# A change to a kernel

A Trainium2 kernel in raw Bass. Each change is traced through the code before it is run; then its result is given, and at the end why.

## The inputs

From the reference program:

~~~python
kernel_name = 'mk_perceiver_d1_seqx_r4_6a655e'
~~~

The reference program's inputs, by name, type and shape:

~~~text
x: float32 [32, 64, 256]
ctx_1024: float32 [32, 1601, 256]
L0_attn_Wr: float32 [256, 256]
L0_attn_Wk: float32 [256, 256]
L0_attn_Wv: float32 [256, 256]
L0_attn_Ww: float32 [256, 256]
L0_attn_Wo: float32 [256, 256]
L0_ffn_gate_w: float32 [8, 256]
L0_ffn_w1: float32 [8, 704, 256]
L0_ffn_w2: float32 [8, 256, 704]
L0_ffn_w3: float32 [8, 704, 256]
L0_ffn_sw1: float32 [704, 256]
L0_ffn_sw2: float32 [256, 704]
L0_ffn_sw3: float32 [704, 256]
~~~

## The kernel

This version passes the check below. Parts that the changes do not touch are left out, as marked.

~~~python
from contextlib import ExitStack
import numpy as np
# ... lines 3 to 8 stand in the diff
ACT = mybir.ActivationFunctionType
AX = mybir.AxisListType
P = 128
B, T, D = 32, 64, 256
N = 1601
KC = D // P
TILES = B * T // P
SEGS = 8
L = -(-N // SEGS)
GB = P // SEGS
GROUPS = B // GB
STEPS = T + SEGS - 1
SLOTS = STEPS + 1
W = L + 1
BIG = 1e30
QC = 2 * L
# ... lines 25 to 30 stand in the diff
CTILES = CH // P
E, HID = 8, 704
HH = HID // 2
HC3 = -(-HH // P)
CB = 4
# ... lines 36 to 42 stand in the diff
        self.sem, self.value = sem, value
class Lane:
    def __init__(self, engine, sem):
        self.engine, self.sem, self.count, self.seen = engine, sem, 0, {}
    def wait(self, *ticks):
        for t in ticks:
            if t is not None and self.seen.get(t.sem.name, 0) < t.value:
                self.seen[t.sem.name] = t.value
                self.engine.wait_ge(t.sem, t.value)
    def do(self, op, *waits):
        self.wait(*waits)
        self.count += 1
        op(self.engine).then_inc(self.sem, 1)
        return Tick(self.sem, self.count)
    def more(self, op, *waits):
        self.wait(*waits)
        op(self.engine)
class Slot:
    def __init__(self, sem):
        self.sem, self.count = sem, 0
    def dma(self, lane, out, in_, *waits):
        lane.wait(*waits)
        self.count += 16
        lane.engine.dma_start(out, in_).then_inc(self.sem, 16)
        return Tick(self.sem, self.count)
def bc(ap, n, at):
    ap = ap.unsqueeze(at)
    return ap.to_broadcast([n if k == at else s for k, s in enumerate(ap.shape)])
def interleave(main, other, each):
    for _ in main:
        for _ in range(each):
# ... lines 74 to 84 left out
def run(steps):
    for _ in steps:
        pass
def build(nc, x, ctx_nat, ctx_tr, wr_t, wk, wv_t, ww_t, wo_t, gate_t, w1_t, w3_t, w2_t, out):
    stack = ExitStack()
    with stack:
        sem = lambda name: stack.enter_context(nc.semaphore(name))
        psum = [stack.enter_context(nc.psum_tensor(f"bank{i}", [P, 512], F32)) for i in range(8)]
        pe, dve, act, pool, sp = (Lane(engine, sem(f"{n}_done")) for engine, n in (
            (nc.tensor, "pe"), (nc.vector, "dve"), (nc.scalar, "act"), (nc.gpsimd, "pool"), (nc.sync, "sp")))
        everyone = lambda: [Tick(l.sem, l.count) for l in (pe, dve, act, pool)]
        latents2 = nc.dram_tensor("latents2", (B * T, D), F32).ap()
        sorted_in = nc.dram_tensor("sorted_in", (MOE_TILES * P, D), F32).ap()
# ... lines 98 to 104 stand in the diff
            return nc.alloc_sbuf_tensor_at(name, [P] + list(free), dt, offset=at)
        def zone(size):
            at = cursor[0]
            cursor[0] += size + (-size) % 32
            return at
        ident = place("ident", [P])
        ones = place("ones", [P])
# ... lines 112 to 117 stand in the diff
        seg, shift_rows, tiny = place("seg", [1]), place("shift_rows", [1]), place("tiny", [1])
        first_big = place("first_big", [1])
        start = place("start", [1])
# ... lines 121 to 126 stand in the diff
        mv = place("mv", [TILES, 2])
        ln_a, ln_b, ln_c, ln_d = (place(f"ln_{c}", [TILES]) for c in "abcd")
        shifted, reach = place("shifted", [1]), place("reach", [1])
        rms, rms2 = place("rms", [CTILES]), place("rms2", [CTILES])
        lg, sc, top8 = place("lg", [CTILES, E]), place("sc", [CTILES, E]), place("top8", [CTILES, 8])
        idx, ssum, den = place("idx", [CTILES, 8], U32), place("ssum", [CTILES]), place("den", [CTILES])
        idxf = place("idxf", [CTILES, 2])
        weight = place("weight", [TILES, 2])
        chosen = place("chosen", [2, TILES, E])
        slot_f, slot_i = place("slot_f", [TILES, 2]), place("slot_i", [TILES, 2], U32)
# ... lines 137 to 143 stand in the diff
        W_UP, W_DN = 2 * KC * HID * 4, 2 * HC3 * D * 4
        end_at = nc.sbuf_usable_end // 32 * 32
        kept_at = end_at - (W_UP + W_DN + 2 * KC * CH * 4)
        def at(offset):
            cursor[0] = offset
        at(lat_at)
        latT = place("latT", [KC, B * T])
        table = []
        for g in range(GROUPS):
            at(table_at[g])
# ... lines 154 to 160 stand in the diff
        across = place("across", [CB, L])
        best = place("best", [L])
# ... lines 163 to 178 stand in the diff
        act_s = [place(f"act_s{i}", [HH]) for i in range(2)]
        hid = [place(f"hid{i}", [HH]) for i in range(2)]
        hidT = [place(f"hidT{i}", [HC3, P]) for i in range(2)]
        at(lat_at)
        xr = place("xr", [TILES, D])
        at(align_end)
        w_r, w_v, w_w, w_o, w_ks = (place(n, [KC, D]) for n in ("w_r", "w_v", "w_w", "w_o", "w_ks"))
        w_g = place("w_g", [KC, E])
        hT = place("hT", [KC, CH])
# ... lines 188 to 207 left out
        back = [place(f"back{i}", [D]) for i in range((kept_at - cursor[0]) // (D * 4))]
# ... lines 209 to 213 left out
        reset, prod = place("reset", [E, TILES]), place("prod", [TILES, E])
# ... lines 215 to 222 left out
        c_rowP = iota(rowP[:, :], [[P, CT]], 1, 1)
# ... lines 224 to 236 left out
        c_zeros = pool.do(lambda e: e.memset(zeros[:, :], 0.0))
        c_ones = dve.do(lambda e: e.memset(ones[:, :], 1.0))
        c_tiny = dve.do(lambda e: e.memset(tiny[:, :], 1e-30))
        t0 = dve.do(lambda e: e.tensor_single_scalar(seg_i[:, :], lane_i[:, :], SEGS - 1, ALU.bitwise_and), c_lane)
        c_seg = dve.do(lambda e: e.tensor_copy(seg[:, :], seg_i[:, :]), t0)
        c_first = dve.do(lambda e: e.tensor_scalar(first_big[:, :], seg[:, :], 0.0, BIG, ALU.is_equal, ALU.mult), c_seg)
        c_start = dve.do(lambda e: e.tensor_scalar(start[:, :], seg[:, :], 0.0, BIG, ALU.is_gt, ALU.mult), c_seg)
# ... lines 244 to 249 stand in the diff
        def layer_norm(src_, dst, n, *ready):
            for t in range(n):
                s = dve.do(lambda e: e.bn_stats(stats[:, t % 4, :], src_[:, t, :]), *ready)
                last = dve.do(lambda e: e.bn_aggr(mv[:, t, :], stats[:, t % 4, :]), s)
            v, r, a, c, d = mv[:, 0:n, 1], ln_a[:, 0:n], ln_b[:, 0:n], ln_c[:, 0:n], ln_d[:, 0:n]
            k = dve.do(lambda e: e.tensor_scalar(a, v, EPS_LN, None, ALU.add), last)
            k1 = act.do(lambda e: e.activation(r, a, ACT.Sqrt), k)
            k2 = dve.do(lambda e: e.reciprocal(c, r), k1)
            k3 = dve.do(lambda e: e.tensor_tensor(d, r, r, ALU.mult), k1)
            k4 = dve.do(lambda e: e.tensor_tensor(d, a, d, ALU.subtract), k3)
            k5 = dve.do(lambda e: e.scalar_tensor_tensor(d, d, 0.5, c, ALU.mult, ALU.mult), k4, k2)
            k6 = dve.do(lambda e: e.tensor_tensor(r, r, d, ALU.add), k5)
            k7 = dve.do(lambda e: e.reciprocal(c, r), k6)
            dve.wait(k7)
            for t in range(n):
                last = dve.do(lambda e: e.tensor_scalar(dst[:, t, :], src_[:, t, :], mv[:, t, 0:1], ln_c[:, t:t + 1],
                                                        ALU.subtract, ALU.mult))
            return last
        def transpose_pair(src_, t, dst, scale, bank, *ready):
            pe.wait(bank_free[bank], c_ident, *ready)
            for k in range(KC):
                for j in range(2):
                    tick = pe.do(lambda e: e.transpose(psum[bank][:, (2 * k + j) * P:(2 * k + j + 1) * P],
                                                       src_[:, t + j, k * P:(k + 1) * P], ident[:, :]))
            bank_free[bank] = act.do(lambda e: e.activation(dst, psum[bank][:, :].rearrange("p (k n) -> p k n", k=KC),
# ... lines 275 to 298 stand in the diff
                return
            pair, half = divmod(n, 2)
            c0, c1 = half * HC, min(N, (half + 1) * HC)
            for b in range(2):
                ctxT_got[n] = ctxT_in[n % 2].dma(
                    sp, ctxT[n % 2][:, b, :, 0:c1 - c0],
                    ctx_tr[2 * pair + b].rearrange("(k p) i -> p k i", p=P)[:, :, c0:c1], *ctxT_free[n % 2])
        def clear_table(g, *ready):
            tb = table[g]
            pool.do(lambda e: e.memset(tb[:, 0:SEGS, :], BIG), *ready)
            pool.do(lambda e: e.memset(tb[:, T + 1:SLOTS, :], BIG))
            pool.do(lambda e: e.memset(tb[:, SEGS:T + 1, 1 + N - (SEGS - 1) * L:W], BIG))
            return pool.do(lambda e: e.memset(tb[:, SEGS:T + 1, 0:1], BIG))
        def unit_rows(u):
            return min(N, (u % QUARTERS + 1) * QC) - u % QUARTERS * QC
# ... lines 314 to 360 stand in the diff
                    m = min(L, nq - s * L)
                    sg = 2 * q + s
                    part = (2 * pair + b) % GB * SEGS + sg
                    dist_sent[i] = dist_out[i].dma(
                        sp, table[g][part:part + 1, 1 + sg:1 + sg + T, 1:1 + m],
                        dist[i][b * T:(b + 1) * T, s * L:s * L + m], done, cleared)
# ... lines 367 to 380 stand in the diff
        shift_free, code_free, min_free = [None], [None], [None, None]
        path_ready = {}
# ... lines 383 to 389 stand in the diff
                a, c = above[:, 0:n, :], across[:, 0:n, :]
                side = pool.do(lambda e: e.tensor_tensor(c, left, diag, ALU.subtract), *ready, code_free[0])
# ... lines 392 to 401 stand in the diff
            halo = scan_done = None
            filler = iter(())
            for step in range(STEPS):
                prev, cur = tb[:, step, :], tb[:, step + 1, :]
                cm = col_min[step // CB % 2][:, step % CB, :]
                m = dve.do(lambda e: e.tensor_tensor(cm, prev[:, 1:W], prev[:, 0:L], ALU.min), halo, scan_done,
                           min_free[step // CB % 2])
                next(filler, None)
                first = start[:, 0:1] if step == 0 else cur[:, 0:1]
                scan_done = dve.do(lambda e: e.tensor_tensor_scan(cur[:, 1:W], cm, cur[:, 1:W], first, ALU.min, ALU.add), m)
# ... lines 412 to 426 left out
            t_old = dve.do(lambda e: e.memset(th[:, STEPS:SLOTS], float(N)), code_free[0])
            for step in range(STEPS - 1, -1, -1):
                code, old, new = tb[:, step, 1:W], th[:, step + 1:step + 2], th[:, step:step + 1]
                a = dve.do(lambda e: e.scalar_tensor_tensor(best[:, :], row1[:, :], old, code, ALU.is_le, ALU.mult), t_old)
                s = dve.do(lambda e: e.stream_shuffle(shifted[:, 0:1], old, upwards), shift_free[0], t_old)
                r = dve.do(lambda e: e.tensor_reduce(reach[:, 0:1], best[:, :], AX.X, ALU.max), a)
                t_old = dve.do(lambda e: e.scalar_tensor_tensor(new, shifted[:, 0:1], not_last[:, 0:1], reach[:, 0:1],
                                                                ALU.mult, ALU.max), s, r)
                shift_free[0] = t_old
                if step >= T:
# ... lines 437 to 496 stand in the diff
        rec_in = Slot(sem("rec_in"))
        def load_recurrence():
            for tile_, source in ((w_k, wk), (w_r, wr_t), (w_v, wv_t), (w_w, ww_t), (w_o, wo_t), (w_g, gate_t)):
                got = rec_in.dma(sp, tile_[:, :, :], source.rearrange("(k p) n -> p k n", p=P), *distances_done)
            for k in range(KC):
                pe.wait(got, c_blocks, bank_free[3 + k])
                for oc in range(KC):
                    tick = pe.do(lambda e: e.matmul(psum[3 + k][:, oc * P:(oc + 1) * P], w_k[:, oc, k * P:(k + 1) * P],
                                                    blocks[:, :], start=True, stop=True))
                bank_free[3 + k] = act.do(lambda e: e.activation(w_ks[:, k, :], psum[3 + k][:, 0:D], ACT.Copy), tick, got)
            return bank_free[3 + KC - 1]
        latents2_out = Slot(sem("latents2_out"))
# ... lines 509 to 511 left out
        def recurrence(c):
            t0 = c * CTILES
            free = chunk_end[c - 1]
# ... lines 515 to 520 left out
            def project(w, oc, bank):
                pe.wait(bank_free[bank], hT_done, recurrence_ready)
# ... lines 523 to 546 left out
            pe.wait(m2_done, bank_free[2])
# ... lines 548 to 552 left out
            r1 = bank_free[2] = dve.do(lambda e: e.tensor_scalar(rms[:, :], psum[2][:, 0:CTILES], 1.0 / D, EPS_RMS,
                                                                 ALU.mult, ALU.add), tick)
            r2 = act.do(lambda e: e.activation(rms2[:, :], rms[:, :], ACT.Sqrt), r1)
            r3 = dve.do(lambda e: e.reciprocal(rms[:, :], rms2[:, :]), r2)
            yield
            for t in range(CTILES):
                bank = 4 + t % 2
                pe.wait(bank_free[bank], m_done)
# ... lines 561 to 575 left out
            pe.wait(h2_done, bank_free[2])
# ... lines 577 to 597 left out
            dve.do(lambda e: e.tensor_tensor(weight[:, t0:t0 + CTILES, :], top8[:, :, 0:2], bc(den[:, :], 2, 2), ALU.mult), g11)
            for k in range(2):
                gate_done = dve.do(lambda e: e.tensor_tensor(
                    chosen[:, k, t0:t0 + CTILES, :], bc(expert_io[:, :], CTILES, 1),
                    idxf[:, :, k:k + 1].to_broadcast([P, CTILES, E]), ALU.is_equal), g9, c_expert)
            chunk_end[c] = [mix_read, squares_read, gate_done, h2_done]
            yield
        w_in = {}
        src_in = [Slot(sem(f"src_in{i}")) for i in range(3)]
        y_out = [Slot(sem(f"y_out{i}")) for i in range(2)]
# ... lines 608 to 615 stand in the diff
                                              src_free[k % 3])
        def experts(units):
            state = {}
            def prepare(j):
                kind, t = units[j]
                if kind == "shared":
                    state[j] = dict(x=lambda k: h2T[t // CTILES % 2][:, k, t % CTILES * P:(t % CTILES + 1) * P],
                                    ready=[h2T_ready[t // CTILES], shared_ready],
# ... lines 624 to 626 left out
                pe.wait(loaded[t], bank_free[5], c_ident)
# ... lines 628 to 634 left out
                pe.wait(experts_known)
# ... lines 636 to 639 left out
            def up(h):
                j, half = divmod(h, 2)
                s, i = state[j], h % 2
                for m in range(2):
                    bank = 2 * i + m
                    pe.wait(bank_free[bank], *s["ready"])
                    for k in range(KC):
                        tick = pe.do(lambda e: e.matmul(psum[bank][:, 0:HH], s["x"](k), s["up"](m, k, half * HH),
                                                        start=(k == 0), stop=(k == KC - 1)))
                    if m == 0:
                        bank_free[bank] = silu = act.do(lambda e: e.activation(act_s[i][:, :], psum[bank][:, 0:HH], ACT.Silu),
                                                        tick, act_free[i])
                if half:
                    if units[j][0] == "shared":
# ... lines 654 to 665 stand in the diff
                hid_free[i] = tick
                full = HH // P
                a = act.do(lambda e: e.activation(hidT[i][:, 0:full, :], psum[4][:, 0:full * P].rearrange(
                    "p (c n) -> p c n", c=full), ACT.Copy), tick, hidT_free[i])
                r = HH - full * P
                d = dve.do(lambda e: e.tensor_copy(hidT[i][0:r, full, :], psum[4][0:r, full * P:(full + 1) * P]), tick,
                           hidT_free[i], a)
                bank_free[4] = d
                s[("T", half)] = [a, d]
            def down_(h):
                j, half = divmod(h, 2)
                s, i = state[j], h % 2
                kind, t = units[j]
                bank = 6 + j % 2
                pe.wait(*s[("T", half)])
                if half == 0:
                    pe.wait(bank_free[bank])
                for c in range(HC3):
                    r = min(P, HH - c * P)
                    tick = pe.do(lambda e: e.matmul(psum[bank][:, 0:D], hidT[i][0:r, c, :], s["dn"](r, half * HC3 + c),
                                                    start=(half == 0 and c == 0), stop=(half == 1 and c == HC3 - 1)))
                hidT_free[i] = tick
# ... lines 688 to 694 stand in the diff
                    bank_free[bank] = done_ = dve.do(lambda e: e.tensor_copy(y_sb[y][:, :], psum[bank][:, 0:D]), tick,
                                                     y_sent[y], *routed_ready)
                    y_sent[y] = y_out[y].dma(sp, sorted_out[t * P:(t + 1) * P, :], y_sb[y][:, :], done_)
                del state[j]
            n = 2 * len(units)
            prepare(0)
            for h in range(n + 2):
                if h < n:
                    up(h)
                if h % 2 == 0 and h // 2 + 1 < len(units):
# ... lines 705 to 709 left out
                yield
        def load_weights(slot, up_tile, dn_tile, n, *ready, parts=("up", "dn")):
            if "up" in parts:
                for m, source in enumerate((w1_t, w3_t)):
                    tick = slot.dma(sp, up_tile[:, m, :, :], source[n].rearrange("(k p) n -> p k n", p=P), *ready)
            if "dn" in parts:
                full = HH // P
                for half in range(2):
                    r0 = half * HH
                    slot.dma(sp, dn_tile[:, half * HC3:half * HC3 + full, :],
# ... lines 720 to 727 stand in the diff
        def behind_first():
            yield from add_rows(range(0, 4))
            yield from together(recurrence(0), add_rows(range(4, 8)))
            yield from together(recurrence(1), shared_tiles(0))
            yield from shared_tiles(1)
        interleave(align(1), behind_first(), 1)
        table1_done = Tick(dve.sem, dve.count)
        up_in, dn_in = Slot(sem("up_in")), Slot(sem("dn_in"))
# ... lines 736 to 745 left out
        reload = Slot(sem("reload"))
# ... lines 747 to 753 left out
        pe.wait(bank_free[0], bank_free[1], c_before, both)
# ... lines 755 to 757 left out
        bank_free[1] = s1
# ... lines 759 to 774 left out
        bank_free[0] = p2
# ... lines 776 to 781 left out
        sort_out = Slot(sem("sort_out"))
        pool.wait(slots_known, h2n_got, sorted_clear)
        for t in range(TILES):
            for k in range(2):
                sort_out.count += 16
                pool.engine.indirect_dma_start(
                    out=sorted_in[:, :], out_offset=bass.IndirectOffsetOnAxis(ap=slot_i[:, t, k:k + 1], axis=0),
                    in_=h2n[:, t, :], in_offset=None).then_inc(sort_out.sem, 16)
        sorted_done = Tick(sort_out.sem, sort_out.count)
        routed_ready = [sorted_done, slots_known, experts_known]
        for n in range(early, E):
            up_got = load_weights(up_in, w_up[:, n], None, n, sorted_done, *rec_done, parts=("up",))
# ... lines 794 to 821 stand in the diff
    from concourse.bass_utils import run_bass_kernel_spmd as run
    experts = lambda w, s: np.concatenate([np.asarray(w), np.asarray(s)[None]], axis=0).transpose(0, 2, 1)
    arrays = dict(
        x=x, ctx_nat=ctx_1024, ctx_tr=np.asarray(ctx_1024).transpose(0, 2, 1),
        wr_t=np.asarray(L0_attn_Wr).T, wk=L0_attn_Wk, wv_t=np.asarray(L0_attn_Wv).T, ww_t=np.asarray(L0_attn_Ww).T,
        wo_t=np.asarray(L0_attn_Wo).T, gate_t=np.asarray(L0_ffn_gate_w).T,
        w1_t=experts(L0_ffn_w1, L0_ffn_sw1), w3_t=experts(L0_ffn_w3, L0_ffn_sw3), w2_t=experts(L0_ffn_w2, L0_ffn_sw2))
    arrays = {f"{n}_dram": np.ascontiguousarray(a) for n, a in arrays.items()}
    nc = bacc.Bacc("TRN2", target_bir_lowering=False, num_devices=1)
    aps = [nc.dram_tensor(n, a.shape, mybir.dt.from_np(a.dtype), kind="ExternalInput").ap() for n, a in arrays.items()]
    result = nc.dram_tensor("out_dram", (B, T, D), F32, kind="ExternalOutput").ap()
    build(nc, *aps, result)
    return run(nc, [arrays], core_ids=[0]).results[0]["out_dram"]
~~~

## The check

Each version is built for the chip and then run in the instruction-level simulator with its race detector on. The run must end, and the outputs must be finite and agree with the reference within bounds. A version can fail by a data race, a semaphore race, a deadlock, NaN or inf, wrong values, a read of memory that it has not written, or a refusal by the build. The simulator fills memory that was never written with NaN and refuses most reads of bytes that still belong to an earlier tile.

## Change 1, to the kernel above

~~~diff
--- before.py
+++ after.py
@@ -3,6 +3,7 @@
 import concourse.bass as bass
 from concourse import mybir
 F32 = mybir.dt.float32
+BF16 = mybir.dt.bfloat16
 I32 = mybir.dt.int32
 U32 = mybir.dt.uint32
 ALU = mybir.AluOpType
@@ -25,6 +26,8 @@
 QUARTERS = SEGS // 2
 HC = 2 * QC
 CT = -(-N // P)
+CTH = -(-CT // 2)
+ROWS_RING = 5
 HEADS, HD = 16, 16
 CH = 512
 CHUNKS = B * T // CH
@@ -36,7 +39,7 @@
 MOE_TILES = 2 * TILES + E - 1
 EPS_LN = 1e-5
 EPS_RMS = float(np.finfo(np.float32).eps)
-TIE = -2e-37
+TIE = -4e-37
 HALF_RSQRT_MAGIC = float(0x5F3759DF - 0x00800000)
 class Tick:
     def __init__(self, sem, value):
@@ -98,7 +101,7 @@
         sorted_out = nc.dram_tensor("sorted_out", (MOE_TILES * P, D), F32).ap()
         cursor = [nc.sbuf_base + (-nc.sbuf_base) % 32]
         def place(name, free, dt=F32):
-            size = int(np.prod(free)) * 4
+            size = int(np.prod(free)) * mybir.dt.size(dt)
             at = cursor[0]
             cursor[0] += size + (-size) % 32
             assert cursor[0] <= nc.sbuf_usable_end, (name, cursor[0], nc.sbuf_usable_end)
@@ -112,6 +115,7 @@
         before = place("before", [P])
         blocks = place("blocks", [P])
         row1 = place("row1", [L])
+        row75 = place("row75", [L])
         rowP = place("rowP", [CT])
         lane_i = place("lane_i", [1], I32)
         seg_i = place("seg_i", [1], I32)
@@ -121,6 +125,7 @@
         not_last = place("not_last", [1])
         inject = place("inject", [STEPS])
         expert_io = place("expert_io", [E])
+        zeros = place("zeros", [D])
         bb = place("bb", [TILES])
         threshold = [place(f"threshold{g}", [SLOTS]) for g in range(GROUPS)]
         stats = place("stats", [4, 6])
@@ -137,7 +142,7 @@
         tile_expert = place("tile_expert", [MOE_TILES], I32)
         lat_at = zone(TILES * D * 4)
         TABLE = SLOTS * W * 4
-        PATH = -(-(3 * CT * D + 3 * CT * T + 2 * (T + 1) + 16) * 4 // 32) * 32
+        PATH = -(-(ROWS_RING * CTH * D + 4 * CT * T + 2 * (T + 1) + 16) * 4 // 32) * 32
         HALF_TILES = 2 * (2 * HH + HC3 * P) * 4
         table_at = [zone(max(TABLE, PATH + HALF_TILES)), zone(TABLE)]
         work_at = cursor[0]
@@ -154,7 +159,6 @@
             table.append(place(f"table{g}", [SLOTS, W]))
         at(table_at[1])
         lat, latn = place("lat", [TILES, D]), place("latn", [TILES, D])
-        zeros = place("zeros", [D])
         at(work_at)
         col_min = [place(f"col_min{i}", [CB, L]) for i in range(2)]
         above = place("above", [CB, L])
@@ -163,16 +167,15 @@
         align_end = cursor[0]
         ctxT = [place(f"ctxT{i}", [2, KC, HC]) for i in range(2)]
         sq = [place(f"sq{i}", [2, KC, QC]) for i in range(2)]
-        sqs = [place(f"sqs{i}", [2, QC]) for i in range(2)]
         z = [place(f"z{i}", [QC]) for i in range(2)]
         root = [place(f"root{i}", [QC]) for i in range(2)]
-        root2 = place("root2", [QC])
-        slope = place("slope", [QC])
+        root2 = [place(f"root2{i}", [QC]) for i in range(2)]
+        slope = [place(f"slope{i}", [QC]) for i in range(2)]
         dist = [place(f"dist{i}", [QC]) for i in range(2)]
         at(table_at[0])
-        rows_c = [place(f"rows_c{i}", [CT, D]) for i in range(3)]
-        on_path = [place(f"on_path{i}", [CT, T]) for i in range(2)]
-        below = place("below", [CT, T])
+        rows_c = [place(f"rows_c{i}", [CTH, D]) for i in range(ROWS_RING)]
+        on_path = [place(f"on_path{i}", [CT, T]) for i in range(3)]
+        from_row, to_row = place("from_row", [CT, T], BF16), place("to_row", [CT, T], BF16)
         cuts = [place(f"cuts{i}", [T + 1]) for i in range(2)]
         assert cursor[0] <= table_at[0] + PATH
         at(table_at[0] + PATH)
@@ -244,6 +247,7 @@
         c_nlast = dve.do(lambda e: e.tensor_single_scalar(not_last[:, :], seg[:, :], float(SEGS - 1), ALU.is_lt), c_seg)
         t1 = dve.do(lambda e: e.tensor_scalar(shift_rows[:, :], seg[:, :], float(L), None, ALU.mult), c_seg)
         c_row1 = dve.do(lambda e: e.tensor_scalar(row1[:, :], row1[:, :], shift_rows[:, 0:1], None, ALU.add), t1, c_row)
+        c_row75 = dve.do(lambda e: e.tensor_scalar(row75[:, :], row1[:, :], -0.25, None, ALU.add), c_row1)
         t2 = dve.do(lambda e: e.tensor_scalar(inject[:, :], inject[:, :], seg[:, 0:1], None, ALU.subtract), c_seg, c_step)
         c_inject = dve.do(lambda e: e.tensor_scalar(inject[:, :], inject[:, :], float(T), float(N), ALU.is_ge, ALU.mult), t2)
         bank_free = [None] * 8
@@ -275,24 +279,29 @@
                                                             ACT.Copy, scale=scale), tick, *ready)
             return bank_free[bank]
         x_tiles = x.rearrange("b t d -> (b t) d").rearrange("(n p) d -> p n d", p=P)
-        lat_in = Slot(sem("lat_in"))
-        got_lat = lat_in.dma(sp, lat[:, :, :], x_tiles)
-        clear_sorted = Slot(sem("clear_sorted"))
-        sorted_clear = clear_sorted.dma(sp, sorted_in.rearrange("(k p) d -> p k d", p=P), bc(zeros[:, :], MOE_TILES, 1),
-                                        c_zeros)
-        lat_done = layer_norm(lat, latn, TILES, got_lat)
-        for t in range(TILES):
-            norm_sq = act.do(lambda e: e.activation(lat[:, t, :], latn[:, t, :], ACT.Square,
-                                                    accum_out=bb[:, t:t + 1]), lat_done)
-        for t in range(0, TILES, 2):
-            latT_done = transpose_pair(latn, t, latT[:, :, t * P:(t + 2) * P], -2.0, t // 2 % 2, lat_done)
-        prologue_done = [norm_sq, latT_done, lat_done]
+        latents_ready = {}
+        lat_got = {}
+        def load_latents():
+            for c in range(CHUNKS):
+                lat_got[c] = Slot(sem(f"lat_in{c}")).dma(sp, lat[:, c * CTILES:(c + 1) * CTILES, :],
+                                                         x_tiles[:, c * CTILES:(c + 1) * CTILES, :])
+        def latents(c):
+            t0 = c * CTILES
+            tiles = slice(t0, t0 + CTILES)
+            done = layer_norm(lat[:, tiles, :], latn[:, tiles, :], CTILES, lat_got[c])
+            for t in range(t0, t0 + CTILES):
+                norm_sq = act.do(lambda e: e.activation(lat[:, t, :], latn[:, t, :], ACT.Square,
+                                                        accum_out=bb[:, t:t + 1]), done)
+            for t in range(t0, t0 + CTILES, 2):
+                turned = transpose_pair(latn, t, latT[:, :, t * P:(t + 2) * P], -2.0, 6 + t // 2 % 2, done)
+                latents_ready[t] = latents_ready[t + 1] = turned
+            for t in range(t0, t0 + CTILES):
+                latents_ready[t] = turned
         ctxT_in = [Slot(sem(f"ctxT_in{i}")) for i in range(2)]
         ctxT_free, ctxT_got = [[], []], {}
         dist_out = [Slot(sem(f"dist_out{i}")) for i in range(2)]
         dist_sent = [None, None]
-        sq_free, sqs_free, z_free, root_free = [None, None], [None, None], [None, None], [None, None]
-        single = dict(root2=None, slope=None)
+        sq_free, unit_free = [None, None], [None, None]
         table_ready = {}
         def load_ctxT(n):
             if n >= 2 * TILES:
@@ -314,47 +323,51 @@
         def squares(u):
             n, q = divmod(u, 2)
             nq, i = unit_rows(u), u % 2
-            s = act.do(lambda e: e.activation(sq[i][:, :, :, 0:nq], ctxT[n % 2][:, :, :, q * QC:q * QC + nq], ACT.Square),
-                       ctxT_got[n], sq_free[i])
-            added_ = pool.do(lambda e: e.tensor_tensor(sqs[i][:, :, 0:nq], sq[i][:, :, 0, 0:nq], sq[i][:, :, 1, 0:nq],
-                                                       ALU.add), s, sqs_free[i])
-            sq_free[i] = added_
-            return s, added_
-        def distance_unit(u, sq_ticks, cleared, dve_busy):
+            return act.do(lambda e: e.activation(sq[i][:, :, :, 0:nq], ctxT[n % 2][:, :, :, q * QC:q * QC + nq], ACT.Square),
+                          ctxT_got[n], sq_free[i])
+        def distance_products(u, squared):
             n, half = divmod(u, 2)
             pair, q = divmod(u, QUARTERS)
             nq, i, bank = unit_rows(u), u % 2, u % 3
             ps = psum[bank]
-            pe.wait(ctxT_got[n], bank_free[bank], *prologue_done, c_ones)
+            pe.wait(ctxT_got[n], bank_free[bank], latents_ready[pair], c_ones)
             for k in range(KC):
                 for b in range(2):
                     read_ctxT = pe.do(lambda e: e.matmul(
                         ps[b * T:(b + 1) * T, 0:nq], latT[:, k, pair * P + b * T:pair * P + (b + 1) * T],
                         ctxT[n % 2][:, b, k, half * QC:half * QC + nq], start=(k == 0), stop=False))
-            for b in range(2):
-                tick = pe.do(lambda e: e.matmul(ps[b * T:(b + 1) * T, 0:nq], ones[:, 0:T], sqs[i][:, b, 0:nq],
-                                                start=False, stop=True), sq_ticks[1])
-            sqs_free[i] = tick
-            ctxT_free[n % 2] = [read_ctxT, sq_ticks[0]]
+            for k in range(KC):
+                for b in range(2):
+                    tick = pe.do(lambda e: e.matmul(ps[b * T:(b + 1) * T, 0:nq], ones[:, 0:T], sq[i][:, b, k, 0:nq],
+                                                    start=False, stop=(k == KC - 1)), squared)
+            sq_free[i] = tick
+            ctxT_free[n % 2] = [read_ctxT, squared]
             if half:
                 load_ctxT(n + 2)
-            zi, ri, r2, di, sl = z[i][:, 0:nq], root[i][:, 0:nq], root2[:, 0:nq], dist[i][:, 0:nq], slope[:, 0:nq]
+            return tick
+        def distance_roots(u, product, dve_busy):
+            pair, i, nq, bank = u // QUARTERS, u % 2, unit_rows(u), u % 3
+            zi, ri = z[i][:, 0:nq], root[i][:, 0:nq]
             if dve_busy:
-                z_done = act.do(lambda e: e.activation(zi, ps[:, 0:nq], ACT.Relu, bias=bb[:, pair:pair + 1]), tick, z_free[i])
+                z_done = act.do(lambda e: e.activation(zi, psum[bank][:, 0:nq], ACT.Relu, bias=bb[:, pair:pair + 1]),
+                                product, unit_free[i])
             else:
-                z_done = dve.do(lambda e: e.tensor_scalar(zi, ps[:, 0:nq], bb[:, pair:pair + 1], 0.0, ALU.add, ALU.max),
-                                tick, z_free[i])
+                z_done = dve.do(lambda e: e.tensor_scalar(zi, psum[bank][:, 0:nq], bb[:, pair:pair + 1], 0.0, ALU.add,
+                                                          ALU.max), product, unit_free[i])
             bank_free[bank] = z_done
-            root_done = act.do(lambda e: e.activation(ri, zi, ACT.Sqrt, bias=tiny[:, 0:1]), z_done, root_free[i], c_tiny)
-            sq_done = act.do(lambda e: e.activation(r2, ri, ACT.Square), root_done, single["root2"])
-            slope_done = dve.do(lambda e: e.tensor_scalar(sl.bitcast(I32), zi.bitcast(I32), -0.5, HALF_RSQRT_MAGIC,
-                                                          ALU.mult, ALU.add), z_done, single["slope"])
-            err = dve.do(lambda e: e.tensor_tensor(zi, zi, r2, ALU.subtract), sq_done, slope_done)
-            single["root2"] = err
-            corr = dve.do(lambda e: e.tensor_tensor(zi, zi, sl, ALU.mult), err)
-            single["slope"] = corr
+            root_done = act.do(lambda e: e.activation(ri, zi, ACT.Sqrt, bias=tiny[:, 0:1]), z_done, unit_free[i], c_tiny)
+            sq_done = act.do(lambda e: e.activation(root2[i][:, 0:nq], ri, ACT.Square), root_done)
+            slope_done = dve.do(lambda e: e.tensor_scalar(slope[i][:, 0:nq].bitcast(I32), zi.bitcast(I32), -0.5,
+                                                          HALF_RSQRT_MAGIC, ALU.mult, ALU.add), z_done, unit_free[i])
+            return sq_done, slope_done
+        def distance_finish(u, rooted, cleared, dve_busy):
+            pair, q = divmod(u, QUARTERS)
+            i, nq = u % 2, unit_rows(u)
+            zi, ri, di = z[i][:, 0:nq], root[i][:, 0:nq], dist[i][:, 0:nq]
+            err = dve.do(lambda e: e.tensor_tensor(zi, zi, root2[i][:, 0:nq], ALU.subtract), *rooted)
+            corr = dve.do(lambda e: e.tensor_tensor(zi, zi, slope[i][:, 0:nq], ALU.mult), err)
             done = (pool if dve_busy else dve).do(lambda e: e.tensor_tensor(di, ri, zi, ALU.add), corr, dist_sent[i])
-            z_free[i] = root_free[i] = done
+            unit_free[i] = done
             g = pair * 2 // GB
             for b in range(2):
                 for s in range(2):
@@ -367,14 +380,20 @@
         def distances(g, cleared, dve_busy):
             per = QUARTERS * TILES // GROUPS
             units = range(g * per, (g + 1) * per)
-            sq_ticks = squares(units[0])
+            squared = squares(units[0])
+            rooted = None
             for u in units:
                 ready = u + 1 in units and (u + 1) // 2 in ctxT_got
                 ahead = squares(u + 1) if ready else None
-                distance_unit(u, sq_ticks, cleared, dve_busy)
+                product = distance_products(u, squared)
+                rooting = distance_roots(u, product, dve_busy)
+                if rooted:
+                    distance_finish(u - 1, rooted, cleared, dve_busy)
+                rooted = rooting
                 if u + 1 in units:
-                    sq_ticks = ahead or squares(u + 1)
-                yield
+                    squared = ahead or squares(u + 1)
+                yield
+            distance_finish(u, rooted, cleared, dve_busy)
             table_ready[g] = list(dist_sent)
         down = [31] + list(range(31))
         upwards = list(range(1, 32)) + [0]
@@ -383,7 +402,7 @@
         def align(g):
             tb = table[g]
             dve.wait(*table_ready[g], c_first, c_start, c_row1, c_inject, c_nlast)
-            pool.wait(*table_ready[g])
+            pool.wait(*table_ready[g], c_row75)
             def codes(k0, n, ready):
                 mins = col_min[k0 // CB % 2][:, 0:n, :]
                 left, diag, up = tb[:, k0:k0 + n, 1:W], tb[:, k0:k0 + n, 0:L], tb[:, k0 + 1:k0 + n + 1, 0:L]
@@ -392,10 +411,11 @@
                 gain = pool.do(lambda e: e.tensor_tensor(a, up, mins, ALU.subtract))
                 min_free[k0 // CB % 2] = gain
                 yield
-                half = dve.do(lambda e: e.tensor_scalar(c, c, 0.0, -0.5, ALU.is_ge, ALU.mult), side)
+                sign = act.do(lambda e: e.activation(c, c, ACT.Sign, bias=tiny[:, 0:1]), side, c_tiny)
+                half = act.do(lambda e: e.activation(c, c, ACT.Copy, scale=-0.25), sign)
                 yield
                 tied = dve.do(lambda e: e.scalar_tensor_tensor(a, c, TIE, a, ALU.mult, ALU.add), half, gain)
-                rc = pool.do(lambda e: e.tensor_tensor(c, bc(row1[:, :], n, 1), c, ALU.add), tied)
+                rc = pool.do(lambda e: e.tensor_tensor(c, bc(row75[:, :], n, 1), c, ALU.add), tied)
                 yield
                 yield
                 code_free[0] = dve.do(lambda e: e.scalar_tensor_tensor(left, a, 0.0, c, ALU.is_gt, ALU.mult), rc)
@@ -437,60 +457,74 @@
                     t_old = dve.do(lambda e: e.tensor_tensor(new, new, inject[:, step:step + 1], ALU.max), t_old)
                 yield
             path_ready[g] = t_old
-        cleared0 = clear_table(0)
+        load_latents()
         load_ctxT(0)
         load_ctxT(1)
-        for _ in distances(0, cleared0, False):
-            pass
-        cleared1 = clear_table(1, sorted_clear, *prologue_done)
+        latents(0)
+        cleared0 = clear_table(0)
+        for n, _ in enumerate(distances(0, cleared0, False)):
+            if n % 4 == 0 and n // 4 + 1 < CHUNKS:
+                latents(n // 4 + 1)
+        sorted_clear = Slot(sem("clear_sorted")).dma(
+            sp, sorted_in.rearrange("(k p) d -> p k d", p=P), bc(zeros[:, :], MOE_TILES, 1), c_zeros)
+        cleared1 = clear_table(1, *latents_ready.values(), Tick(act.sem, act.count), Tick(dve.sem, dve.count))
         interleave(distances(1, cleared1, True), align(0), 4)
         distances_done = everyone() + [t for t in dist_sent]
         table0_done = Tick(dve.sem, dve.count)
         x_in = Slot(sem("x_in"))
         got_x = x_in.dma(sp, xr[:, :, :], x_tiles, *distances_done)
-        rows_in = [Slot(sem(f"rows_in{i}")) for i in range(3)]
-        rows_free, rows_got = [[table0_done]] * 3, {}
-        path_free, below_free, cuts_free = [table0_done] * 2, [table0_done], [table0_done] * 2
-        added = {}
-        def load_rows(b):
-            if b >= B:
+        rows_in = [Slot(sem(f"rows_in{i}")) for i in range(ROWS_RING)]
+        rows_free, rows_got = [table0_done] * ROWS_RING, {}
+        path_free, ends_free, cuts_free = [table0_done] * 3, [table0_done], [table0_done] * 2
+        added, masked = {}, {}
+        def load_rows(n):
+            if n >= 2 * B:
                 return
-            i = b % 3
-            full = N // P * P
-            rows_in[i].dma(sp, rows_c[i][:, 0:N // P, :], ctx_nat[b, 0:full, :].rearrange("(t p) d -> p t d", p=P),
-                           *rows_free[i])
-            rows_got[b] = rows_in[i].dma(sp, rows_c[i][0:N - full, N // P, :], ctx_nat[b, full:N, :])
+            pair, half, b = n // 4, n // 2 % 2, n % 2
+            i, t0 = n % ROWS_RING, half * CTH
+            r0, r1 = t0 * P, min(N, (t0 + CTH) * P)
+            full = (r1 - r0) // P
+            source = ctx_nat[2 * pair + b]
+            rows_got[n] = rows_in[i].dma(sp, rows_c[i][:, 0:full, :],
+                                         source[r0:r0 + full * P, :].rearrange("(t p) d -> p t d", p=P), rows_free[i])
+            if r0 + full * P < r1:
+                rows_got[n] = rows_in[i].dma(sp, rows_c[i][0:r1 - r0 - full * P, full, :], source[r0 + full * P:r1, :])
         def path_mask(b):
-            g, i, row = b // GB, b % 2, b % GB * SEGS
+            if b >= B or b // GB not in path_ready or b in masked:
+                return
+            g, i, row, m = b // GB, b % 2, b % GB * SEGS, b % 3
             tick = pe.do(lambda e: e.matmul(psum[2][:, 0:T + 1], ident[:, row:row + 1].to_broadcast([P, P]),
                                             threshold[g][:, 0:T + 1], start=True, stop=True), bank_free[2], path_ready[g])
             bank_free[2] = cut = act.do(lambda e: e.activation(cuts[i][:, :], psum[2][:, 0:T + 1], ACT.Copy), tick,
                                         cuts_free[i])
             rp, lo, hi = bc(rowP[:, :], T, 2), bc(cuts[i][:, 0:T], CT, 1), bc(cuts[i][:, 1:T + 1], CT, 1)
-            a = dve.do(lambda e: e.tensor_tensor(on_path[i][:, :, :], rp, lo, ALU.is_ge), cut, path_free[i], c_rowP)
-            h = dve.do(lambda e: e.tensor_tensor(below[:, :, :], rp, hi, ALU.is_le), below_free[0])
+            dve.do(lambda e: e.tensor_tensor(from_row[:, :, :], rp, lo, ALU.is_ge), cut, ends_free[0], c_rowP)
+            h = dve.do(lambda e: e.tensor_tensor(to_row[:, :, :], rp, hi, ALU.is_le))
             cuts_free[i] = h
-            below_free[0] = pool.do(lambda e: e.tensor_tensor(on_path[i][:, :, :], on_path[i][:, :, :], below[:, :, :],
-                                                              ALU.mult), a, h)
-            return below_free[0]
+            masked[b] = ends_free[0] = pool.do(lambda e: e.tensor_tensor(
+                on_path[m][:, :, :], from_row[:, :, :], to_row[:, :, :], ALU.mult), h, path_free[m])
         def add_rows(pairs):
             for pair in pairs:
-                masks = [path_mask(2 * pair), path_mask(2 * pair + 1)]
+                for b in range(3):
+                    path_mask(2 * pair + b)
                 bank = pair % 2
-                pe.wait(bank_free[bank], *masks, rows_got[2 * pair], rows_got[2 * pair + 1])
-                for t in range(CT):
-                    k = min(P, N - t * P)
-                    for b in range(2):
-                        tick = pe.do(lambda e: e.matmul(psum[bank][b * T:(b + 1) * T, 0:D], on_path[b][0:k, t, :],
-                                                        rows_c[(2 * pair + b) % 3][0:k, t, :], start=(t == 0),
-                                                        stop=(t == CT - 1)))
-                    if t == CT // 2:
-                        yield
-                path_free[0] = path_free[1] = tick
+                pe.wait(bank_free[bank], masked[2 * pair], masked[2 * pair + 1])
+                for half in range(2):
+                    loads = [4 * pair + 2 * half + b for b in range(2)]
+                    pe.wait(*(rows_got[n] for n in loads))
+                    for t in range(half * CTH, min(CT, (half + 1) * CTH)):
+                        k = min(P, N - t * P)
+                        for b in range(2):
+                            tick = pe.do(lambda e: e.matmul(
+                                psum[bank][b * T:(b + 1) * T, 0:D], on_path[(2 * pair + b) % 3][0:k, t, :],
+                                rows_c[loads[b] % ROWS_RING][0:k, t - half * CTH, :], start=(t == 0), stop=(t == CT - 1)))
+                    for n in loads:
+                        rows_free[n % ROWS_RING] = tick
+                    for n in loads:
+                        load_rows(n + ROWS_RING)
+                    yield
                 for b in range(2):
-                    rows_free[(2 * pair + b) % 3] = [tick]
-                for b in range(2):
-                    load_rows(2 * pair + b + 3)
+                    path_free[(2 * pair + b) % 3] = tick
                 bank_free[bank] = added[pair] = dve.do(lambda e: e.tensor_tensor(
                     xr[:, pair, :], xr[:, pair, :], psum[bank][:, 0:D], ALU.add), tick, got_x)
                 yield
@@ -608,8 +642,7 @@
         src_free, srcT_free, y_sent = [None] * 3, [None, None], [None, None]
         act_free, hid_free, hidT_free = [None, None], [None, None], [None, None]
         loaded = {}
-        last_shared = [None]
-        counter = [0]
+        shared_done = {}
         def load_source(k):
             if k < MOE_TILES:
                 loaded[k] = src_in[k % 3].dma(sp, src[k % 3][:, :], sorted_in[k * P:(k + 1) * P, :], *routed_ready,
@@ -654,12 +687,12 @@
                         h2T_free[units[j][1] // CTILES % 2] = tick
                     else:
                         srcT_free[units[j][1] % 2] = tick
-                bank_free[bank] = act_free[i] = s["hid"] = dve.do(lambda e: e.tensor_tensor(
+                bank_free[bank] = act_free[i] = s[("hid", half)] = dve.do(lambda e: e.tensor_tensor(
                     hid[i][:, :], psum[bank][:, 0:HH], act_s[i][:, :], ALU.mult), tick, silu, hid_free[i])
             def turn(h):
                 j, half = divmod(h, 2)
                 s, i = state[j], h % 2
-                pe.wait(bank_free[4], s["hid"])
+                pe.wait(bank_free[4], s[("hid", half)])
                 for c in range(HC3):
                     r = min(P, HH - c * P)
                     tick = pe.do(lambda e: e.transpose(psum[4][0:r, c * P:(c + 1) * P], hid[i][:, c * P:c * P + r], ident[:, :]))
@@ -688,7 +721,7 @@
                 if half == 0:
                     return
                 if kind == "shared":
-                    bank_free[bank] = last_shared[0] = dve.do(lambda e: e.tensor_tensor(
+                    bank_free[bank] = shared_done[t] = dve.do(lambda e: e.tensor_tensor(
                         xr[:, t, :], xr[:, t, :], psum[bank][:, 0:D], ALU.add), tick, *chunk_end[t // CTILES])
                 else:
                     y = t % 2
@@ -720,8 +753,8 @@
                              w2_t[n, r0:r0 + full * P, :].rearrange("(k p) n -> p k n", p=P), *ready)
                     tick = slot.dma(sp, dn_tile[0:HH - full * P, half * HC3 + full, :], w2_t[n, r0 + full * P:r0 + HH, :])
             return tick
-        for b in range(3):
-            load_rows(b)
+        for n in range(ROWS_RING):
+            load_rows(n)
         recurrence_ready = load_recurrence()
         shared_ready = load_weights(Slot(sem("shared_in")), ws_up, ws_dn, E, *distances_done)
         shared_tiles = lambda c: experts([("shared", t) for t in range(c * CTILES, (c + 1) * CTILES)])
@@ -794,28 +827,37 @@
         weights_ready = [up_got, dn_got]
         for k in range(3):
             load_source(k)
-        run(experts([("routed", k) for k in range(MOE_TILES)] + [("shared", t) for t in range(3 * CTILES, TILES)]))
+        run(experts([("routed", k) for k in range(MOE_TILES)]))
         back_in = [Slot(sem(f"back_in{i}")) for i in range(len(back))]
         back_free = [None] * len(back)
         result = Slot(sem("result"))
         out_tiles = out.rearrange("b t d -> (b t) d").rearrange("(n p) d -> p n d", p=P)
-        pool.wait(*y_sent)
-        n = 0
-        for t in range(TILES):
-            for k in range(2):
-                i = n % len(back)
-                n += 1
-                pool.wait(back_free[i], *routed_ready)
-                back_in[i].count += 16
-                pool.engine.indirect_dma_start(
-                    out=back[i][:, :], out_offset=None, in_=sorted_out[:, :],
-                    in_offset=bass.IndirectOffsetOnAxis(ap=slot_i[:, t, k:k + 1], axis=0)).then_inc(back_in[i].sem, 16)
-                back_free[i] = done = dve.do(lambda e: e.scalar_tensor_tensor(
-                    xr[:, t, :], back[i][:, :], weight[:, t, k:k + 1], xr[:, t, :], ALU.mult, ALU.add),
-                    Tick(back_in[i].sem, back_in[i].count), last_shared[0], Tick(dve.sem, dve.count))
-            if t % 4 == 3:
-                end = result.dma(sp, out_tiles[:, t - 3:t + 1, :], xr[:, t - 3:t + 1, :], done)
-        sp.wait(end)
+        def bring_back():
+            pool.wait(*y_sent)
+            n = 0
+            for t in range(TILES):
+                for k in range(2):
+                    i = n % len(back)
+                    n += 1
+                    pool.wait(back_free[i], *routed_ready)
+                    back_in[i].count += 16
+                    pool.engine.indirect_dma_start(
+                        out=back[i][:, :], out_offset=None, in_=sorted_out[:, :],
+                        in_offset=bass.IndirectOffsetOnAxis(ap=slot_i[:, t, k:k + 1], axis=0)).then_inc(back_in[i].sem, 16)
+                    back_free[i] = done = dve.do(lambda e: e.scalar_tensor_tensor(
+                        xr[:, t, :], back[i][:, :], weight[:, t, k:k + 1], xr[:, t, :], ALU.mult, ALU.add),
+                        Tick(back_in[i].sem, back_in[i].count), shared_done[t], xr_done.get(t))
+                    xr_done[t] = done
+                yield
+                if t % 4 == 3:
+                    ends.append(result.dma(sp, out_tiles[:, t - 3:t + 1, :], xr[:, t - 3:t + 1, :], done))
+        xr_done, ends = {}, []
+        last_tiles = list(range(3 * CTILES, TILES))
+        tail = bring_back()
+        for n, _ in enumerate(experts([("shared", t) for t in last_tiles])):
+            next(tail) if n < 3 * CTILES else None
+        run(tail)
+        sp.wait(ends[-1])
 def kernel(x, ctx_1024, L0_attn_Wr, L0_attn_Wk, L0_attn_Wv, L0_attn_Ww, L0_attn_Wo, L0_ffn_gate_w,
            L0_ffn_w1, L0_ffn_w2, L0_ffn_w3, L0_ffn_sw1, L0_ffn_sw2, L0_ffn_sw3):
     import concourse.bacc as bacc
~~~

### Trace

1. Hunks in order.
 - Adds BF16, CTH, ROWS_RING; TIE doubles; `place` sizes by dtype.
 - New `row75`; `zeros` moves out of table zone 1; PATH changes.
 - `sqs` goes; `root2` and `slope` get two copies; five half-size `rows_c`, three `on_path`, bf16 `from_row`/`to_row`.
 - Latents load and normalise in four chunks, on banks 6 and 7.
 - `distance_unit` splits into products, roots and finish, with finish one unit late.
 - `codes` moves the tie sign to ACT and adds `row75`.
 - Start-up order and the waits of `clear_table(1)` change.
 - `load_rows`, `path_mask` and `add_rows` go to half loads and masks one ahead.
 - `s[("hid", half)]` and `shared_done[t]` replace single values.
 - The return gather becomes a generator run beside the last shared tiles.

2. Space. CT = 13, CTH = 7, L = 201, W = 202, SLOTS = 72. New PATH: (5·7·256 + 4·13·64 + 130 + 16)·4 = 49736, rounded to 49760. Placed: 35840 rows, 9984 masks, 2·1664 bf16, 2·288 cuts = 49728, so the assert holds by 32 bytes. Zone 0 is max(58176, 49760 + 8704) = 58464; formerly 50528 + 8704 = 59232. The persistent part gains 1024 + 832 and loses 768, net +1088. The distance buffers lose 6432 and gain 3264, so their end falls by 2080. The recurrence layout moves up 1088 toward `kept_at`; its lines are left out, so that total cannot be formed, and `back` can only lose a slot or two.

3. Latent chunks. CTILES = 4, 32 units per group, `if n % 4 == 0 and n // 4 + 1 < CHUNKS` gives latents(1), (2), (3) at n = 0, 4, 8. Unit u reads tile u // 4; unit 16 needs tile 4, emitted after unit 0, and unit 48 needs tile 12, emitted after unit 8. Every `latents_ready[pair]` exists when used.
 Is scratch reused too early? `mv`, `stats` and `ln_c` of the last chunk are read by DVE only, and each rewrite stands behind a wait that covers those reads: `s` for `mv`, `k7` for `stats`, `k1` (behind `k`) for `ln_c`. `ln_b` is rewritten by ACT after `k`, a DVE tick later than the old k6 and k7. `ln_a` is read by Sqrt, which k2 waited for. No overlap is left.

4. Who orders `bb`? ACT writes it before the transposes' evacuation, whose tick is `latents_ready`. PE waits on it, and the bias reader waits on `product`. For ACT as reader the same PE tick closes the same-engine read after write.

5. Does `clear_table(1)` overwrite live `lat` or `latn`? It waits all `latents_ready` plus the ACT and DVE counts. The PE reads of `latn` precede the ACT evacuations; the load DMAs were waited for by DVE. `zeros` is no longer there, so dropping `sorted_clear` from that wait is harmless. The clearing DMA waits `c_zeros`, and the later scatter still waits `sorted_clear`.

6. Distances, unit 0: squares(0), squares(1), products(0), roots(0), yield. Unit 1: squares(2) waits `sq_free[0]`, the tick of products(0); products(1), roots(1), then finish(0) sets `unit_free[0]`. Unit 2: roots(2) waits that. Last: finish(31) follows the loop, before `table_ready[g]`.
 `err` overwrites z after `*rooted`: `sq_done` follows the Sqrt that reads z, and `slope_done` covers the other reader. `root2` has no wait of its own, but the preceding ACT Sqrt has already waited `unit_free[i]`. `slope` waits it directly.

7. PSUM groups there: k=0 has start for both halves, on partitions 0-63 and 64-127, which are different quadrants, as the Trainium skill's PSUM page requires for two groups open at once in a bank that both have start. The square products then use start=False, stop at k=1. The sum over k formerly made on Pool is now made by accumulation; the value stays equal up to rounding. `ctxT_free` holds the last latent product and the ACT square of the odd unit, which is after the even one.

8. Tie code. c >= 0: Sign(c + 1e-30) = 1, times -0.25; tie adds 1e-37; row75 - 0.25 = row1 - 0.5. c < 0: +0.25; tie adds -1e-37; row75 + 0.25 = row1. With a = 0 and c < 0 the gain is -1e-37, not above zero, as zero was before. A positive gain of rounded distances is far above 1e-37. Quarters up to 1601 are exact, and 1e-37 is a normal fp32. BIG differences stay finite. The code is the same.
 Order: sign waits `side`, half waits `sign`, tied waits `half` and `gain`, rc waits `tied`; the next side waits `code_free`. `row75` is waited for by Pool through `c_row75`.

9. Row ring. Loads 0-4 start. Pair 0, half 0 uses 0, 1 and then loads 5, 6 into slots 0, 1; half 1 uses 2, 3 and loads 7, 8. Pair 1, half 0 uses 4, 5. Pair 15, half 1 uses 62, 63; n >= 64 returns. Half 0 has 896 rows, seven full blocks; half 1 has 705, five full blocks and 65 rows at index 5. The matmul at t = 12 takes k = 65, index 12 - 7 = 5. No unwritten row is read. Both DMAs of a slot are covered by the full count.

10. Masks. Pair 0 makes b = 0, 1, 2. Pair 1 makes 3 and 4 in slots 0 and 1, waiting pair 0's tick. Pair 2 makes 5 and 6 in slots 2 and 0, freed by pair 1. At pair 7, b = 16 is skipped if `path_ready` lacks group 1, and pair 8 asks again. `from_row` waits the previous Pool multiply through `ends_free`; `h` covers both DVE writes. A 0/1 value is exact in bf16, and all these operands are SBUF.
 Is the new yield between the last matmul and the `bank_free` update open? The old code also yielded with the group open, but that closes nothing by itself. The printed bank numbers in the recurrence are 2, 3 + k (load) and 4 + t % 2; `project`'s callers are left out. Within the printed lines no use of bank 0 or 1 falls there.

11. Expert hid: `up(h)` writes the key (hid, half) in state j, and `turn(h)` reads the same key; the call of `turn` is left out, but a turn must follow its up.

12. Tail. The last experts run has n + 2 = 10 iterations, so tiles 0-9 return beside it; `run(tail)` does 10-15 after `shared_done[12..15]` exist. Tiles 8-11 come from left-out lines. k = 0 waits `shared_done[t]`, later than the `weight` write since that add waited `chunk_end`; k = 1 waits `xr_done[t]`. The output DMA after the yield still uses tile t's `done`, a FIFO DVE tick covering four tiles. `pool.wait(*y_sent)` covers every routed store by cumulative counts. The result semaphore is waited at its full total.

13. Deadlock: every printed wait names a tick already emitted, so program emission is a valid order; SP's ring waits depend only on earlier loads. Semaphores grow by five.

14. Weighing: no fault follows from printed lines. The riskiest new access is the on_path slot written one batch ahead, closed by `h, path_free[m]`. Remaining doubt lies in the unseen recurrence layout and bank use. The forecast is a pass.

Verdict before the run: it passes the check (chance of passing: 83 in 100).

### Result

The version passed the check.

## Why change 1 passed

A near version failed with a semaphore race:

~~~text
SemaphoreRace: SP (I-14477) waits for semaphore $138 result >= 16, which can be met by SP (I-14219) (incremented it to 16) and also by SP (I-14474) (incremented it to 64): on hardware the wait may pass after either.
~~~

From that version to this one:

~~~diff
--- before.py
+++ after.py
@@ -858,5 +858,5 @@
             next(tail) if n < 3 * CTILES else None
         run(tail)
-        sp.wait(*ends)
+        sp.wait(ends[-1])
 def kernel(x, ctx_1024, L0_attn_Wr, L0_attn_Wk, L0_attn_Wv, L0_attn_Ww, L0_attn_Wo, L0_ffn_gate_w,
            L0_ffn_w1, L0_ffn_w2, L0_ffn_w3, L0_ffn_sw1, L0_ffn_sw2, L0_ffn_sw3):
~~~

The version passes. Its easiest break is the final wait on the one semaphore `result`. `bring_back` issues an output DMA at t = 3, 7, 11 and 15, and `Slot.dma` adds 16 each time, so `ends` holds values 16, 32, 48 and 64. No wait on `result` stands between those DMAs, so several can be in flight together.

The near version ended with `sp.wait(*ends)`. `Lane.wait` walks the ticks upwards and emits a wait for 16 first. The message shows that wait, `result >= 16`, as one that I-14219 (to 16) or I-14474 (to 64) can meet. The DMA page of the Trainium skill gives the reason: DMAs in flight on one semaphore finish independently, so a partial count names no transfer. `sp.wait(ends[-1])` emits only the wait for 64, the sum of all four increments, which needs every DMA complete.

The rule comes from the message and that page. In the near version a wait for 64 still followed the early ones, so early passing looks harmless there on a chip (not run).

Elsewhere `masked[b]` waits `path_free[m]`, each row load waits its slot's `rows_free[i]`, and `xr_done.get(t)` orders the two adds to a tile.

The trace in hindsight. The forecast was right. Step 12 decides it, but only in a clause, "waited at its full total"; it never asks about partial waits. False steps:
- Step 2: `sqs` loses 6464 bytes, not "6432" (3216 rounds to 3232, twice), so the end falls by 2112, not "2080".
- Step 3: "`ln_b` is rewritten by ACT" is wrong: `r` is `ln_a`, which ACT writes, and Sqrt reads `ln_b`. The conclusion stands.
- Step 13: "depend only on earlier loads" is wrong: `rows_free` holds PE matmul ticks. "Semaphores grow by five" counts only `lat_in` and `rows_in`: `back_in` has one semaphore per `back` slot, and step 2 itself lets `back` lose a slot or two.

Steps 2, 10, 11 and 12 rested partly on left-out lines. The pass settles, for the checker, the doubts on recurrence layout and bank use.

To carry over. When several DMAs in flight share one semaphore, check every wait value against the increments that can reach it. A wait for the total of all issued is safe, while a list of ticks also emits waits for the partial counts.
